# Graph neural network with three attention layers over dense edge-count tables

A Trainium2 kernel in raw Bass, and a series of changes to it. Each change is traced through the code, then its result is given.

The class `Queues` keeps one instruction list per engine; `op` puts waits on the given tokens in front of an instruction and lets its completion raise a semaphore, and `barrier` makes engines wait for all counts that semaphores of the current prefix have reached so far. Edge counts are held as fp16 tables in DRAM; in `general_build` DVE builds one-hot tiles, PE counts them into PSUM and ACT stores the result by DMA, with `s_ohm`, `s_mm`, `s_cut` and `s_st` between the three. Each call of `gat` forms the attention terms, splits the exponentials into factors scaled by a global maximum, and stores features as high and low fp16 parts in `Cy` and `Y` for the first two layers. A range flag computed on DVE is loaded by every engine with `value_load`; where it is set, the branch `exact` computes a softmax with its row maximum for 128 destinations at a time. Buffers live on exit stacks, so bytes of a closed stack go to later buffers.

## The inputs

The reference program's inputs, by name, type and shape:

~~~text
x: float32 [3125, 128]
src: int32 [103125]
dst: int32 [103125]
edge_attr_4: float32 [103125, 4]
edge_weight: float32 [103125]
L0_gnn_W1: float32 [128, 128]
L0_gnn_as1: float32 [4, 32]
L0_gnn_ad1: float32 [4, 32]
L0_gnn_b1: float32 [128]
L0_gnn_W2: float32 [128, 128]
L0_gnn_as2: float32 [4, 32]
L0_gnn_ad2: float32 [4, 32]
L0_gnn_b2: float32 [128]
L0_gnn_W3: float32 [128, 512]
L0_gnn_as3: float32 [4, 128]
L0_gnn_ad3: float32 [4, 128]
L0_gnn_b3: float32 [128]
L1_gnn_w1: float32 [128, 512]
L1_gnn_b1: float32 [512]
L1_gnn_w2: float32 [512, 128]
L1_gnn_b2: float32 [128]
L1_gnn_gamma: float32 [128]
L1_gnn_beta: float32 [128]
L2_gnn_Wk: float32 [6, 128, 128]
L2_gnn_bk: float32 [6, 128]
L2_gnn_bias: float32 [128]
L3_gnn_W_edge: float32 [4, 128, 128]
L3_gnn_b_edge: float32 [4, 128]
L3_gnn_W_ih: float32 [384, 128]
L3_gnn_W_hh: float32 [384, 128]
L3_gnn_b_ih: float32 [384]
L3_gnn_b_hh: float32 [384]
~~~

## The kernel

This version passes the check below. Parts that the changes do not touch are left out, as marked.

~~~python
from contextlib import ExitStack
import concourse.bass as bass
from concourse import mybir
from concourse.alu_op_type import AluOpType as ALU
F32 = mybir.dt.float32
F16 = mybir.dt.float16
BF16 = mybir.dt.bfloat16
I32 = mybir.dt.int32
ACT = mybir.ActivationFunctionType
AX = mybir.AxisListType.X
N = 3125
NB = 25
NP = NB * 128
E = 103125
EC = 808
EP = EC * 128
SLACK = 384
D = 128
H = 4
NT = 7
BIG = -3.0e38
SC = 4096.0
GR = 2
GRG = 4
NW = 13
NXT = 49
GEN = [128, 128, 128, 128, 128, 128, 32]
LNEPS = 1e-5
def tile_w(j):
    return min(512, NP - 512 * j)
class Queues:
    def __init__(self, nc, ctx):
        self.nc, self.ctx = nc, ctx
        self.q = {e: [] for e in ("pe", "dve", "act", "pool", "sp")}
        self.n = {}
        self.sem = {}
        self.own = {}
        self.pre = ""
        self.flag = {}
        self.per = {}
        self.it = None
    def _sem(self, name):
        if name not in self.sem:
            self.sem[name] = self.ctx.enter_context(self.nc.semaphore(f"s_{name}"))
            self.n[name] = 0
            self.own[name] = self.pre
        return self.sem[name]
    def wait(self, e, *tokens):
        most = {}
        flat = list(tokens)
        while flat:
            t = flat.pop(0)
            if isinstance(t, list):
                flat = t + flat
            elif t is not None:
                most[t[0]] = max(t[1], most.get(t[0], 0))
        for name, v in most.items():
            self.q[e].append(lambda eng, name=name, v=v: eng.wait_ge(
                self.sem[name], self.it * self.per[name] + v if name in self.per else v))
    def op(self, e, fn, *tokens):
        self.wait(e, *tokens)
        name = self.pre + e
        s = self._sem(name)
        self.n[name] += 1
        self.q[e].append(lambda eng: fn(eng).then_inc(s, 1))
        return (name, self.n[name])
    def raw(self, e, fn, *tokens):
        self.wait(e, *tokens)
        self.q[e].append(fn)
    def dma(self, e, sem, out, in_, *tokens):
        sem = self.pre + sem
        s = self._sem(sem)
        self.wait(e, *tokens)
        self.n[sem] += 16
        get = lambda a: a() if callable(a) else a
        self.q[e].append(lambda eng: eng.dma_start(get(out), get(in_)).then_inc(s, 16))
        return (sem, self.n[sem])
    def now(self):
        return [(k, v) for k, v in self.n.items() if v and self.own[k] == self.pre]
    def barrier(self, engines=None):
        now = self.now()
        for e in engines or self.q:
            self.wait(e, now)
    def general(self, build, pre="g_", flag="edges"):
        now = self.now()
        outer, self.q = self.q, {e: [] for e in self.q}
        for e in self.q:
            self.wait(e, now)
        was, self.pre = self.pre, pre
        build()
# ... lines 91 to 93 left out
        def branch(e):
            def emit(eng):
                with eng.If(self.flag[flag, e] != 0):
                    for fn in inner[e]:
                        fn(eng)
            return emit
        for e in self.q:
            self.q[e].append(branch(e))
    def loop(self, count, pre, engines, build):
        now = self.now()
# ... lines 104 to 110 left out
        def run(e):
            def emit(eng):
                self.per = turn
                with eng.Fori(0, count) as it:
                    self.it = it
                    for fn in inner[e]:
                        fn(eng)
                self.per = {}
            return emit
        def after(name, v):
            return lambda eng: eng.wait_ge(self.sem[name], v)
        for e in self.q:
            if e in engines:
                self.wait(e, now)
                self.q[e].append(run(e))
            else:
                for k, v in turn.items():
                    self.q[e].append(after(k, v * count))
    def emit(self, e, eng):
        for fn in self.q[e]:
            fn(eng)
def gnn_kernel(nc, x, src, dst, bnd, attr, ew,
               W1, as1, ad1, b1, W2, as2, ad2, b2, W3, as3, ad3, b3,
# ... lines 134 to 136 left out
    P = Queues(nc, ctx)
# ... lines 138 to 142 left out
    def sb(name, shape, dt=F32, c=ctx):
        return c.enter_context(nc.sbuf_tensor(name, shape, dt))
    def dram(name, shape, dt):
        return nc.dram_tensor(name, shape, dt).ap()
    AT = [dram(f"AT{j}", (128, 4 * NB, tile_w(j)), F16) for j in range(NT)]
    AC = dram("AC", (NB, 128, NP), F16)
    AT2 = [dram(f"ATL{j}", (128, 4 * NB, tile_w(j)), F16) for j in range(NT)]
    AC2 = dram("ACL", (NB, 128, NP), F16)
    KT_D = dram("KTAB", (EP + SLACK, 4), F32)
    WS_D = dram("WSUM", (NW * 256,), F32)
    PS = ctx.enter_context(nc.psum_tensor("PS", [128, 8, 512], F32))
    PST = PS[:, 4:8, :].bitcast(F16)
    ident = sb("ident", [128, 128])
    identh = sb("identh", [128, 128], F16)
    io_i = sb("io_i", [128, 400], I32)
    ioh = sb("ioh", [128, 400], F16)
    iof = sb("iof", [128, 128])
    thr_i = sb("thr_i", [128, NW], I32)
    thr = sb("thr", [128, NW])
    thr25 = sb("thr25", [128, NW])
    thr100 = sb("thr100", [128, NW])
    epst = sb("epst", [128, 1])
    xr = sb("xr", [128, NB, D])
    net = sb("net", [128, 2 * NB])
    wmin = sb("wmin", [128, 4])
    flag = sb("flag", [128, 5])
    flag_i = sb("flag_i", [128, 2], I32)
    range_i = sb("range_i", [128, 3], I32)
    c0 = pool(lambda g: g.memset(ident[:], 1.0))
    t_id = pool(lambda g: g.affine_select(out=ident[:], in_=ident[:], compare_op=ALU.is_equal, fill=0.0,
                                          base=0, pattern=[[-1, 128]], channel_multiplier=1), c0)
    t_io = pool(lambda g: g.iota(io_i[:], pattern=[[1, 400]], base=0, channel_multiplier=0))
    t_th = pool(lambda g: g.iota(thr_i[:], pattern=[[256, NW]], base=0, channel_multiplier=GR))
    t_ep = dve(lambda v: v.memset(epst[:], LNEPS))
    t_idh = dve(lambda v: v.tensor_copy(identh[:], ident[:]), t_id)
    t_ioh = dve(lambda v: v.tensor_copy(ioh[:], io_i[:]), t_io)
    t_iof = dve(lambda v: v.tensor_copy(iof[:], io_i[:, 0:128]), t_io)
    t_thr = dve(lambda v: v.tensor_copy(thr[:], thr_i[:]), t_th)
    t_25 = dve(lambda v: v.tensor_scalar(thr25[:], thr[:], 25.0, None, ALU.mult), t_thr)
    t_100 = dve(lambda v: v.tensor_scalar(thr100[:], thr[:], 100.0, None, ALU.mult), t_thr)
# ... lines 183 to 187 left out
    KW = sb("KW", [128, NW, 3, 128], F32, pa)
    pb = ExitStack()
    ewt = sb("ewt", [128, EC], F32, pb)
    dst_i = sb("dst_i", [128, EC], I32, pb)
    src_i = sb("src_i", [128, EC], I32, pb)
    dsn_i = sb("dsn_i", [128, EC], I32, pb)
    att = sb("att", [128, EC, 4], F32, pb)
    mx = sb("mx", [128, EC], F32, pb)
    ne = sb("ne", [128, EC, 3], F32, pb)
    tt = sb("tt", [128, EC], F32, pb)
    di = sb("di", [128, EC], I32, pb)
    df = sb("df", [128, EC], F32, pb)
    k4 = sb("k4", [128, EC, 4], F32, pb)
    tail = sb("tail", [128, 3, 4], F32, pb)
    bb_i = sb("bb_i", [128, EC], I32, pb)
    bb = sb("bb", [128, EC], F32, pb)
    scr = sb("scr", [128, EC], F32, pb)
    nbt = sb("nbt", [128, NW], F32, pb)
    c0f = sb("c0f", [128, NW], F32, pb)
    c0i = sb("c0i", [128, NW], I32, pb)
    drow = sb("drow", [128, NW, 128], I32, pb)
    drf = sb("drf", [128, NW, 128], F32, pb)
    sf = sb("sf", [128, NW], F32, pb)
    si = sb("si", [128, NW], I32, pb)
    win = sb("win", [128, NW, 128, 4], F32, pb)
    win2 = sb("win2", [128, NW, 3, 128], F32, pb)
# ... lines 214 to 231 left out
    def gather(sem, o, tab, ix, *w):
        s = P._sem(sem)
        P.wait("pool", *w)
        P.n[sem] += 16
        P.q["pool"].append(lambda g: g.indirect_dma_start(
            out=o, out_offset=None, in_=tab,
            in_offset=bass.IndirectOffsetOnAxis(ap=ix, axis=0)).then_inc(s, 16))
        return (sem, P.n[sem])
# ... lines 240 to 295 left out
    def load_flag(name, tile, col, *w):
        def emit_on(e):
            def emit(eng):
                P.flag[name, e] = eng.value_load(tile[0:1, col:col + 1], min_val=0, max_val=1)
            return emit
        for e in P.q:
            P.raw(e, emit_on(e), *w)
# ... lines 303 to 326 left out
    ST = [sb(f"ST{i}", [128, 5 * NB, 256], F16, pc) for i in range(2)]
    OM = [sb(f"OM{i}", [128, GR, 5 * NB], F16, pc) for i in range(6)]
    OL = [sb(f"OL{i}", [128, 128], F16, pc) for i in range(6)]
    WS = [sb(f"WS{i}", [128, 128], BF16, pc) for i in range(16)]
    HT = [sb(f"HT{i}", [128, 8, NB], BF16, pc) for i in range(2)]
    WH = [sb(f"WH{i}", [128, 8, 3, NB], BF16, pc) for i in range(3)]
    NG = NP // GR
    NBT = EC // 8
# ... lines 335 to 349 left out
    def deg_sum(i):
        for c in range(8):
            t_we[i] = pe(lambda p, c=c: p.matmul(
                PS[:, 3, 0:3 * NB], WS[8 * (i % 2) + c][:], WH[i % 3][:, c].rearrange("p a h -> p (a h)"),
                start=(i == 0 and c == 0), stop=(i == NBT - 1 and c == 7)), t_ws[i, c], t_ws[i, "w"])
# ... lines 355 to 398 left out
    def general_build():
        q = ExitStack()
        nx = EC + NB
        kall = sb("kall", [128, nx, 4], F32, q)
        kxi = sb("kxi", [128, 2, NB], I32, q)
        gbk = sb("gbk", [128, 3], F32, q)
        gst = sb("gst", [128, 3], F32, q)
        KD = sb("KD", [128, NXT, 3], F32, q)
        OG = sb("OG", [128, NXT, 628], F16, q)
# ... lines 408 to 411 left out
        dpl = sb("dpl", [128, 2, EC], F32, q)
        dpi = sb("dpi", [128, 2, EC], I32, q)
        t = sp("kall", kall[:, 0:EC, :].rearrange("p i c -> p (i c)"), KT_D[0:EP, :].rearrange("(p i) c -> p (i c)", p=128))
        pool(lambda g: g.iota(kxi[:, 0, :], pattern=[[128 * 25 + 1, NB]], base=0, channel_multiplier=25))
# ... lines 416 to 426 left out
        for j in range(NT):
            if not GEN[j]:
                continue
            s_ohm, s_mm, s_cut, s_st = (P._sem(f"g_{n}{j}") for n in ("ohm", "mm", "cut", "st"))
            dve(lambda v, j=j: v.memset(gbk[:, 0:1], 400.0 * 128 * j))
            dve(lambda v, j=j: v.memset(gbk[:, 1:2], 100.0 * 128 * j))
            def hot(v, j=j, s_ohm=s_ohm, s_mm=s_mm, s_cut=s_cut, s_st=s_st):
                with v.Fori(0, GEN[j]) as g:
                    v.memset(tot[:], 0.0)
                    with v.Fori(0, nx // NXT) as b:
                        v.drain()
                        v.tensor_tensor(KD[:], kall[:, bass.ds(b * NXT, NXT), 0:3],
                                        gbk[:].unsqueeze(1).broadcast_to([128, NXT, 3]), ALU.subtract)
                        v.drain()
                        for c in range(NXT):
                            v.tensor_scalar(OG[:, c, 0:400], ioh[:, 0:400], KD[:, c, 0:1], None, ALU.is_equal)
                            v.tensor_scalar(OG[:, c, 400:500], ioh[:, 0:100], KD[:, c, 1:2], None, ALU.is_equal)
                            v.tensor_scalar(OG[:, c, 500:628], ioh[:, 0:128], KD[:, c, 2:3], None, ALU.is_equal)
                        v.drain()
                        v.sem_inc(s_ohm, 1)
                        v.wait_ge(s_mm, g * (nx // NXT) + b + 1)
                        v.tensor_tensor(tot[:], tot[:], PS[:, 0, 0:500], ALU.add)
                    v.drain()
                    v.wait_ge(s_st, g * 64 + 1)
                    v.tensor_copy(dc(part[:, 0, 0:400]), tot[:, 0:400].rearrange("p (d c) -> p d c", d=GRG))
                    v.tensor_copy(dc(part[:, 0, 400:500]), tot[:, 400:500].rearrange("p (d c) -> p d c", d=GRG))
                    v.drain()
                    for a, b in ((0, 400), (400, 500)):
                        v.tensor_tensor(dc(part[:, 1, a:b]), tot[:, a:b].rearrange("p (d c) -> p d c", d=GRG),
                                        dc(part[:, 0, a:b]), ALU.subtract)
                    v.tensor_tensor(gbk[:], gbk[:], gst[:], ALU.add)
                    v.drain()
                    v.sem_inc(s_cut, 1)
            def count(p, j=j, s_ohm=s_ohm, s_mm=s_mm):
                with p.Fori(0, GEN[j]) as g:
                    with p.Fori(0, nx // NXT) as b:
                        p.wait_ge(s_ohm, g * (nx // NXT) + b + 1)
                        for c in range(NXT):
                            mm = p.matmul(PS[:, 0, 0:500], OG[:, c, 500:628], OG[:, c, 0:500],
                                          start=(c == 0), stop=(c == NXT - 1))
                        mm.then_inc(s_mm, 1)
            def store(a, j=j, s_cut=s_cut, s_st=s_st):
                a.sem_inc(s_st, 1)
                with a.Fori(0, GEN[j]) as g:
                    a.wait_ge(s_cut, g + 1)
                    for i, (ta, tc) in enumerate(((AT[j], AC), (AT2[j], AC2))):
                        a.dma_start(ta[:, :, bass.ds(g * GRG, GRG)],
                                    part[:, i, 0:400].rearrange("p (c d) -> p c d", d=GRG)).then_inc(s_st, 16)
                        a.dma_start(tc[:, :, bass.ds(g * GRG + 512 * j, GRG)].rearrange("h l d -> l h d"),
                                    part[:, i, 400:500].rearrange("p (c d) -> p c d", d=GRG)).then_inc(s_st, 16)
                    a.wait_ge(s_st, g * 64 + 65)
            P.barrier()
            P.raw("dve", hot)
            P.raw("pe", count)
            P.raw("act", store)
            s_j = P._sem(f"g_end{j}")
            P.n[f"g_end{j}"] += 1
            P.raw("act", lambda a, s_j=s_j: a.sem_inc(s_j, 1))
            P.barrier()
        t = sp("kall", dpi[:, 0, :], dst[0:EP].rearrange("(p i) -> p i", p=128))
        t1 = dve(lambda v: v.tensor_scalar(dpi[:, 1, :], dpi[:, 0, :], 7, None, ALU.logical_shift_right), t)
        t1 = dve(lambda v: v.tensor_copy(dpl[:, 1, :], dpi[:, 1, :]), t1)
        t1 = dve(lambda v: v.tensor_scalar(dpi[:, 0, :], dpi[:, 0, :], 127, None, ALU.bitwise_and), t1)
        dve(lambda v: v.tensor_copy(dpl[:, 0, :], dpi[:, 0, :]), t1)
        dve(lambda v: v.memset(net[:, NB:2 * NB], 0.0))
        def into():
            for c in range(8):
                col = lambda a, c=c: a[:, bass.ds(P.it * 8 + c, 1)]
                dve(lambda v, c=c, col=col: v.tensor_tensor(
                    wsd[:, c, :], iof[:], col(dpl[:, 0, :]).broadcast_to([128, 128]), ALU.is_equal))
                t = dve(lambda v, c=c, col=col: v.tensor_tensor(
                    wsh[:, c, :], iof[:, 0:NB], col(dpl[:, 1, :]).broadcast_to([128, NB]), ALU.is_equal))
                t = dve(lambda v, c=c, col=col: v.tensor_tensor(
                    wsh[:, c, :], wsh[:, c, :], col(kall[:, 0:EC, 3]).broadcast_to([128, NB]), ALU.mult), t)
                tm = pe(lambda p, c=c: p.matmul(PS[:, 0, 0:NB], wsd[:, c, :], wsh[:, c, :],
                                                start=(c == 0), stop=(c == 7)), t)
            dve(lambda v: v.tensor_tensor(net[:, NB:2 * NB], net[:, NB:2 * NB], PS[:, 0, 0:NB], ALU.add), tm)
# ... lines 504 to 509 left out
    def to_cols(rows, dst_T, *w):
        last = {}
        for j in range(NT):
            for q in range(tile_w(j) // 128):
                t = pe(lambda p, j=j, q=q: p.transpose(PS[:, j % 4, 128 * q:128 * q + 128],
                                                       rows[:, 4 * j + q, :], ident[:]),
                       *w, last.get(j - 4))
            last[j] = act(lambda s, j=j: s.copy(dst_T[:, 512 * j:512 * j + tile_w(j)],
                                                PS[:, j % 4, 0:tile_w(j)]), t)
        return last[NT - 1]
    def layernorm(rows, t1, t2, *w):
        m, r = t2[:, 0, :], t2[:, 1, :]
        bc = lambda a: a.unsqueeze(2).broadcast_to([128, NB, D])
        t = dve(lambda v: v.tensor_reduce(m, rows[:], AX, ALU.add), *w)
        t = dve(lambda v: v.tensor_scalar(m, m, 1.0 / D, None, ALU.mult), t)
        t = dve(lambda v: v.tensor_tensor(rows[:], rows[:], bc(m), ALU.subtract), t)
        t = act(lambda s: s.square(t1[:], rows[:]), t)
        t = dve(lambda v: v.tensor_reduce(r, t1[:], AX, ALU.add), t)
        t = act(lambda s: s.activation(r, r, ACT.Sqrt, bias=epst[:], scale=1.0 / D), t)
        t = dve(lambda v: v.reciprocal(r, r), t)
        return dve(lambda v: v.tensor_tensor(rows[:], rows[:], bc(r), ALU.mult), t)
    to_cols(xr, hA)
    P.barrier()
    SMAX = 16384.0
    STEP = 2.0 ** 60
    def gat(l, hin, hout, W, a_s, a_d, bias):
        last = l == 3
        C = 128 if last else 32
        C1 = C + 1
        F = H * C
        g = ExitStack()
        Wt = sb(f"W{l}", [128, F + 8], F32, g)
        bcol = sb(f"bc{l}", [128, 128 if last else 1], F32, g)
        acol = sb(f"ac{l}", [128, NB, 8], F32, g)
        rows = sb(f"ro{l}", [128, NB, 128], F32, g)
        red = sb(f"re{l}", [128, 16], F32, g)
        G = sb(f"G{l}", [128, 16], F32, g)
        rng = sb(f"rn{l}", [128, 8], F32, g)
        rng_i = range_i[:, l - 1:l]
        m = ExitStack()
        if last:
            y = sb("y3", [128, NB, H, C1], F32, m)
        else:
            Y = sb(f"Y{l}", [128, NB, H, 4 * C1], F16, m)
            Cy = sb(f"Cy{l}", [128, NB, 2, H, C1], F16, m)
            nega = sb(f"na{l}", [128, NB, 4], F32, m)
            a60 = sb(f"a6{l}", [128, NB, 4], F32, m)
            qd = sb(f"qd{l}", [128, NB, 4], F32, m)
        brow = sb(f"br{l}", [128, H, NP], F32, m)
        w1 = sb(f"w1{l}", [128, NB, 4], F32, m)
        w0 = sb(f"w0{l}", [128, NB, 4], F32, m)
# ... lines 561 to 564 left out
        dif = sb(f"df{l}", [128, NB, 4], F32, u)
        if not last:
            xp = sb(f"xp{l}", [128, NB, H, C], F32, u)
            xk = sb(f"xk{l}", [128, NB, H], F32, u)
            yf = [sb(f"yf{l}{i}", [128, NB, H, C1], F32, u) for i in range(2)]
            xa = yf[0][:, :, :, 0:C]
        if last:
# ... lines 572 to 577 left out
        for s in range(2):
            t1 = dve(lambda v, s=s: v.tensor_tensor(tmp[:], Wt[:, 0:F], ab[:, s, :], ALU.mult), t)
            t = dve(lambda v, s=s: v.tensor_reduce(Wt[:, F + 4 * s:F + 4 * s + 4],
                                                   tmp.rearrange("p (h c) -> p h c", h=H), AX, ALU.add), t1)
        t_wa = t
        t_wr = dve(lambda v: v.tensor_copy(
# ... lines 584 to 590 left out
        else:
# ... lines 592 to 602 left out
            t_xp = e[j]
        t1 = dve(lambda v: v.tensor_reduce(red[:, 0:4], acol[:, :, 0:4].rearrange("p k h -> p h k"), AX, ALU.max),
                 t_ac)
        na = dif if last else nega
        t = dve(lambda v: v.tensor_scalar(na[:], acol[:, :, 0:4], -1.0, None, ALU.mult), t_ac)
        t = dve(lambda v: v.tensor_reduce(red[:, 4:8], na.rearrange("p k h -> p h k"), AX, ALU.max), t)
        nred = 8
        if not last:
            nred = 12
            t = act(lambda s: s.activation(xa, xp[:], ACT.Abs), t_xp)
            t = dve(lambda v: v.tensor_reduce(xk[:], xa, AX, ALU.max), t)
            t = dve(lambda v: v.tensor_reduce(red[:, 8:12], xk.rearrange("p k h -> p h k"), AX, ALU.max), t)
        t_G = pool(lambda q: q.partition_all_reduce(G[:, 0:nred], red[:, 0:nred], 128, bass.bass_isa.ReduceOp.max),
                   t, t1)
        t = dve(lambda v: v.tensor_tensor(rng[:, 0:4], G[:, 0:4], G[:, 4:8], ALU.add), t_G)
        t = dve(lambda v: v.tensor_scalar(rng[:, 0:4], rng[:, 0:4], 80.0 if last else 12.0, None, ALU.is_gt), t)
        t = dve(lambda v: v.tensor_reduce(rng[:, 4:5], rng[:, 0:4], AX, ALU.max), t)
        t = dve(lambda v: v.tensor_tensor(rng[:, 4:5], rng[:, 4:5], flag[:, 3:4], ALU.max), t)
        t_fl = dve(lambda v: v.tensor_copy(rng_i, rng[:, 4:5]), t)
        bh = lambda a: a.unsqueeze(1).broadcast_to([128, NB, 4])
        t = dve(lambda v: v.tensor_tensor(dif[:], acol[:, :, 0:4], bh(G[:, 0:4]), ALU.subtract), t_G)
        t = dve(lambda v: v.tensor_scalar(dif[:], dif[:], -80.0, None, ALU.max), t)
        t_w1 = act(lambda s: s.activation(w1[:], dif[:], ACT.Exp, scale=0.8 if last else 1.0), t)
        t_w0 = act(lambda s: s.activation(w0[:], dif[:], ACT.Exp, scale=0.2), t)
        eb = {}
        n = 0
        for h in range(H):
            for j in range(NT):
                wd = tile_w(j)
                cs = slice(512 * j, 512 * j + wd)
                b = 4 + n % 4
                t = pe(lambda p, h=h, cs=cs, b=b, wd=wd: p.matmul(
                    PS[:, b, 0:wd], wrep[:, h, :], hin[:, cs], start=True, stop=True), t_wr, eb.get(n - 4))
                if last:
                    eb[n] = dve(lambda v, h=h, cs=cs, b=b, wd=wd: v.tensor_scalar(
                        brow[:, h, cs], PS[:, b, 0:wd], G[:, h:h + 1], 0.0, ALU.add, ALU.max), t, t_G)
                elif n % 2:
                    eb[n] = dve(lambda v, h=h, cs=cs, b=b, wd=wd: v.tensor_copy(brow[:, h, cs], PS[:, b, 0:wd]), t)
                else:
# ... lines 642 to 648 left out
        if last:
            e = {}
            for k in range(NB):
                t = pe(lambda p, k=k: p.matmul(PS[:, 1 + k % 3, :], hin[:, 128 * k:128 * k + 128], Wt[:, 0:F],
                                               start=True, stop=True), t_wa, e.get(k - 3))
                e[k] = dve(lambda v, k=k: v.tensor_tensor(
                    y[:, k, :, 0:C], PS[:, 1 + k % 3, :].rearrange("p (h c) -> p h c", h=H),
                    w0[:, k, :].unsqueeze(2).broadcast_to([128, H, C]), ALU.mult), t, t_w0)
            t_y = [e[NB - 1], act(lambda s: s.copy(y[:, :, :, C], w0[:]), t_w0)]
        else:
            t = dve(lambda v: v.tensor_tensor(qd[:], acol[:, :, 4:8], bh(G[:, 0:4]), ALU.add), t_G)
            t = dve(lambda v: v.tensor_scalar(qd[:], qd[:], 0.0, None, ALU.max), t)
            t_qd = act(lambda s: s.activation(qd[:], qd[:], ACT.Exp, scale=-0.8), t)
            t_60 = dve(lambda v: v.tensor_scalar(a60[:], acol[:, :, 0:4], STEP, None, ALU.mult))
            t = dve(lambda v: v.tensor_scalar(G[:, 8:12], G[:, 8:12], 1e-30, None, ALU.max))
            t = dve(lambda v: v.reciprocal(red[:, 8:12], G[:, 8:12]), t)
            t = dve(lambda v: v.tensor_scalar(red[:, 8:12], red[:, 8:12], SMAX, None, ALU.mult), t)
            t_y = []
            t_fx = None
            for i, (w, tw) in enumerate(((w0, t_w0), (w1, t_w1))):
                t1 = act(lambda s, w=w, i=i: s.mul(yf[i][:, :, :, C], w[:], SMAX), tw)
                t2 = dve(lambda v, w=w, i=i: v.tensor_tensor(w[:], w[:], bh(red[:, 8:12]), ALU.mult), t, t1)
                t2 = dve(lambda v, w=w, i=i: v.tensor_tensor(yf[i][:, :, :, 0:C], xp[:], bc(w[:], C), ALU.mult), t2)
                hi, lo = (Cy[:, :, 0], Cy[:, :, 1]) if i == 0 else (Y[:, :, :, 0:C1], Y[:, :, :, C1:2 * C1])
                t2 = act(lambda s, i=i, hi=hi: s.copy(hi, yf[i][:]), t1, t2)
                t3 = dve(lambda v, i=i, hi=hi, lo=lo: v.tensor_tensor(lo, yf[i][:], hi, ALU.subtract), t2)
                t_y.append(t3)
                if i == 0:
                    t_y.append(act(lambda s: s.mul(Y[:, :, :, 2 * C1:3 * C1], Cy[:, :, 0], -1.0), t2))
                    t_y.append(pool(lambda q: q.tensor_scalar(Y[:, :, :, 3 * C1:4 * C1], Cy[:, :, 1], -1.0, None,
                                                              ALU.mult), t3))
        P.barrier()
        u.close()
        ring = sb(f"cr{l}", [128, 30, 512], F16, m)
        if last:
            NM = 6
            Mb = [hout[:, 512 * i:512 * i + 512] for i in range(NM)]
            rc = sb("rc3", [128, 4], F32, m)
        else:
            NM = 8
            Mb = [sb(f"Mb{l}{i}", [128, 512], F16, m) for i in range(NM)]
            Sg = [sb(f"Sg{l}{i}", [128, 512], F16, m) for i in range(4)]
            ev = hout[:, 0:96 * C1].rearrange("p (d c) -> p d c", d=4)
            sa = sb(f"sa{l}", [128, 4, 8, C1], F32, m)
            sc = sb(f"sc{l}", [128, 4, 4, C1], F32, m)
            rc = sb(f"rc{l}", [128, 4, 4], F32, m)
        n = ns = 0
# ... lines 696 to 698 left out
        def drain(j, t):
            nb = tile_w(j) // 128
            if last:
                for d in range(nb):
                    for s in range(2):
                        t1 = dve(lambda v, d=d, s=s: v.reciprocal(
                            rc[:, 2 * s:2 * s + 2],
                            PS[:, 2 * d + s, 0:2 * C1].rearrange("p (h c) -> p h c", h=2)[:, :, C]), t, b_free.get("rc"))
                    for h in range(H):
                        src_ = PS[:, 2 * d + h // 2, C1 * (h % 2):C1 * (h % 2) + C]
                        o = rows[:, 4 * j + d, :]
                        if h == 0:
                            t1 = dve(lambda v, o=o, src_=src_, h=h: v.tensor_scalar(
                                o, src_, rc[:, h:h + 1], None, ALU.mult), t1)
                        else:
                            t1 = dve(lambda v, o=o, src_=src_, h=h: v.scalar_tensor_tensor(
                                out=o, in0=src_, scalar=rc[:, h:h + 1], in1=o, op0=ALU.mult, op1=ALU.add), t1)
                    b_free[2 * d] = b_free[2 * d + 1] = b_free["rc"] = t1
                return
            tv = []
            for d in range(nb):
                b_free[2 * d + 1] = act(lambda s, d=d: s.copy(ev[:, d, 12 * C1:24 * C1], PS[:, 2 * d + 1, 0:12 * C1]),
                                        t, b_free.get("ev"))
                b_free[2 * d] = dve(lambda v, d=d: v.tensor_copy(ev[:, d, 0:12 * C1], PS[:, 2 * d, 0:12 * C1]),
                                    t, b_free.get("ev"))
                tv += [b_free[2 * d], b_free[2 * d + 1]]
            mv = ev[:, 0:nb, 0:16 * C1].rearrange("p d (g s c) -> p d g s c", s=2, c=C1)
            cv = ev[:, 0:nb, 16 * C1:24 * C1].rearrange("p d (s h c) -> p d s h c", s=2, c=C1)
            mg = sa[:, 0:nb].rearrange("p d (h g) c -> p d h g c", g=2)
            scv = sc[:, 0:nb]
            qv = qd[:, 4 * j:4 * j + nb, :].unsqueeze(3).broadcast_to([128, nb, 4, C1])
            xm = G[:, 8:12].unsqueeze(1).broadcast_to([128, nb, 4])
            for d in range(nb):
                t1 = pool(lambda q, d=d: q.tensor_tensor(sa[:, d], mv[:, d, :, 0, :], mv[:, d, :, 1, :], ALU.add),
                          tv, b_free.get("hr"))
                t2 = pool(lambda q, d=d: q.tensor_tensor(scv[:, d], cv[:, d, 0], cv[:, d, 1], ALU.add))
            b_free["ev"] = t2
            for d in range(nb):
                t2 = pool(lambda q, d=d: q.tensor_tensor(scv[:, d], scv[:, d], mg[:, d, :, 1, :], ALU.add), t1, t2)
            t2 = pool(lambda q: q.tensor_tensor(scv, scv, qv, ALU.mult), t2)
            for d in range(nb):
                t3 = pool(lambda q, d=d: q.tensor_tensor(scv[:, d], scv[:, d], mg[:, d, :, 0, :], ALU.add), t2)
            t1 = dve(lambda v: v.reciprocal(rc[:, 0:nb], sc[:, 0:nb, :, C]), t3)
            t1 = dve(lambda v: v.tensor_tensor(rc[:, 0:nb], rc[:, 0:nb], xm, ALU.mult), t1)
            b_free["hr"] = pool(lambda q: q.tensor_tensor(
                rows[:, 4 * j:4 * j + nb, :].rearrange("p d (h c) -> p d h c", h=4), sc[:, 0:nb, :, 0:C],
                rc[:, 0:nb].unsqueeze(3).broadcast_to([128, nb, 4, C]), ALU.mult), t1)
# ... lines 746 to 806 left out
        def exact():
            q = ExitStack()
            xq = sb(f"xq{l}", [128, NB, F], F32, q)
            arow = sb(f"aw{l}", [128, H, NP], F32, q)
            wq = sb(f"wq{l}", [128, H, 128], F32, q)
            SG = sb(f"sg{l}", [128, NB, 128], F16, q)
            ct = sb(f"ct{l}", [128, NP], F32, q)
            T = hout
            U = sb(f"U{l}", [128, NP], F32, q)
            cur = sb(f"cu{l}", [128, 8], F32, q)
            sm = sb(f"sm{l}", [128, 4], F32, q)
            def zeros():
                zer = SG.rearrange("p a b -> p (a b)")
                t = dve(lambda v: v.memset(zer, 0.0))
                for k in range(NB):
                    sp("z", AC2[k], zer, t)
# ... lines 823 to 825 left out
            for h in range(H):
                for j in range(NT):
                    cs = slice(512 * j, 512 * j + tile_w(j))
                    t1 = pe(lambda p, h=h, j=j, cs=cs: p.matmul(PS[:, 0, 0:tile_w(j)], wq[:, h, :], hin[:, cs],
                                                                start=True, stop=True), t, e)
                    e = dve(lambda v, h=h, j=j, cs=cs: v.tensor_copy(arow[:, h, cs], PS[:, 0, 0:tile_w(j)]), t1)
            for k in range(NB):
                t1 = pe(lambda p, k=k: p.matmul(PS[:, 0, 0:F], hin[:, 128 * k:128 * k + 128], Wt[:, 0:F],
                                                start=True, stop=True), e)
                e = dve(lambda v, k=k: v.tensor_copy(xq[:, k, :], PS[:, 0, 0:F]), t1)
            def block():
                at = lambda tab: lambda: tab[:, :, bass.ds(P.it * 128, 128)].rearrange("h l d -> l h d")
                e = None
                for i, tab in enumerate((AC, AC2)):
# ... lines 840 to 842 left out
                            PST[:, c // 8, 128 * (c % 8):128 * (c % 8) + 128], SG[:, c, :], identh[:]), t, e)
                    pv = PST.rearrange("p b c -> p (b c)")[:, 0:NP]
                    if i == 0:
                        e = dve(lambda v, pv=pv: v.tensor_copy(ct[:], pv), t1)
                    else:
                        e = dve(lambda v, pv=pv: v.tensor_tensor(ct[:], ct[:], pv, ALU.add), t1, e)
                t_cu = dve(lambda v: v.tensor_copy(
                    cur[:].unsqueeze(1), acol[:, bass.ds(P.it, 1), :]))
                end = None
                for h in range(H):
                    b = cur[:, 4 + h:5 + h]
                    t_mk = dve(lambda v: v.tensor_scalar(U[:], ct[:], 0.0, BIG, ALU.is_equal, ALU.mult), e, end)
                    t = dve(lambda v, h=h: v.tensor_tensor(T[:], U[:], arow[:, h, :], ALU.add), t_mk, t_cu, end)
                    t = dve(lambda v: v.tensor_reduce(sm[:, 0:1], T[:], AX, ALU.max), t)
                    t = dve(lambda v, b=b: v.tensor_tensor(sm[:, 0:1], sm[:, 0:1], b, ALU.add), t)
                    tm = dve(lambda v: v.scalar_tensor_tensor(
                        out=sm[:, 1:2], in0=sm[:, 0:1], scalar=0.2, in1=sm[:, 0:1], op0=ALU.mult, op1=ALU.max), t)
                    t = dve(lambda v, h=h, b=b: v.tensor_scalar(T[:], arow[:, h, :], b, None, ALU.add), tm)
                    t = dve(lambda v: v.scalar_tensor_tensor(
                        out=T[:], in0=T[:], scalar=0.2, in1=T[:], op0=ALU.mult, op1=ALU.max), t)
                    t = dve(lambda v: v.tensor_scalar(T[:], T[:], sm[:, 1:2], 0.0, ALU.subtract, ALU.min), t)
                    t = act(lambda s: s.activation(T[:], T[:], ACT.Exp), t)
                    t_p = dve(lambda v: v.tensor_tensor(T[:], T[:], ct[:], ALU.mult), t)
                    t = dve(lambda v: v.tensor_reduce(sm[:, 2:3], T[:], AX, ALU.add), t_p)
                    t_r = dve(lambda v: v.reciprocal(sm[:, 3:4], sm[:, 2:3]), t)
                    ec = {}
                    for j in range(NT):
                        for d in range(tile_w(j) // 128):
                            t = pe(lambda p, j=j, d=d: p.transpose(
                                PS[:, j % 2, 128 * d:128 * d + 128], T[:, 512 * j + 128 * d:512 * j + 128 * d + 128],
                                ident[:]), t_p, ec.get(j - 2))
                        ec[j] = act(lambda s, j=j: s.copy(U[:, 512 * j:512 * j + tile_w(j)],
                                                          PS[:, j % 2, 0:tile_w(j)]), t)
                    for k in range(NB):
                        t = pe(lambda p, k=k, h=h: p.matmul(
                            PS[:, 2, 0:C], U[:, 128 * k:128 * k + 128], xq[:, k, C * h:C * h + C],
                            start=(k == 0), stop=(k == NB - 1)), ec[NT - 1], end)
                    if last and h:
                        end = dve(lambda v: v.scalar_tensor_tensor(
                            out=rows[:, bass.ds(P.it, 1), :], in0=PS[:, 2, 0:C].unsqueeze(1), scalar=sm[:, 3:4],
                            in1=rows[:, bass.ds(P.it, 1), :], op0=ALU.mult, op1=ALU.add), t, t_r)
                    else:
                        end = dve(lambda v, h=h: v.tensor_scalar(
                            rows[:, bass.ds(P.it, 1), 0 if last else C * h:C if last else C * h + C],
                            PS[:, 2, 0:C].unsqueeze(1), sm[:, 3:4], None, ALU.mult), t, t_r)
            P.loop(NB, f"b{l}_", ("pe", "dve", "act"), block)
            q.close()
        load_flag(f"range{l}", rng_i, 0, t_fl)
        P.general(exact, f"x{l}_", f"range{l}")
        if not last:
            lastj = {}
            for j in range(NT):
# ... lines 895 to 913 left out
    def split(rows, hi, lo, *w):
        t = act(lambda s: s.mul(hi[:], rows[:], SC), *w)
        return dve(lambda v: v.scalar_tensor_tensor(out=lo[:], in0=rows[:], scalar=SC, in1=hi[:],
                                                    op0=ALU.mult, op1=ALU.subtract), t)
# ... lines 918 to 947 left out
    def rest1():
        t = None
        for k in range(NB):
            tc = sp("cf", Cf[0][:], AC2[k], t)
            for part in (hh[0], hl[0]):
                for j in range(NT):
                    t = pe(lambda p, k=k, j=j, part=part: p.matmul(
                        PS[:, j, 0:tile_w(j)], part[:, k, :], Cf[0][:, 512 * j:512 * j + tile_w(j)],
                        start=False, stop=True, skip_group_check=True), tc)
# ... lines 957 to 1115 left out
                def rest3(step=step, j=j, ty=ty, wd=wd, ubank=ubank, sh=sh, sl=sl, ab=Ab[(n + 1) % 3]):
                    ta = sp("ab", ab[:, :, 0:wd], AT2[j][:, NB * ty:NB * ty + NB, :])
                    for k in range(NB):
                        for part in (sh, sl):
                            pe(lambda p, k=k, part=part: p.matmul(
                                PS[:, ubank, 0:wd], part[:, k, :], ab[:, k, 0:wd],
                                start=False, stop=True, skip_group_check=True), ta)
                        if step == 0:
                            pe(lambda p, k=k: p.matmul(
                                PS[0:4, 7, 0:wd], sel[:, ty, :], ab[:, k, 0:wd],
                                start=False, stop=True, skip_group_check=True), ta)
# ... lines 1127 to 1191 left out
    t = sp("out", out[128 * (NB - 1):N, :], xr[0:N - 128 * (NB - 1), NB - 1, :])
    P.wait("sp", t)
    q.close()
    pd.close()
    block = ctx.enter_context(nc.Block())
    @block.sync
    def _(eng):
        P.emit("sp", eng)
    @block.gpsimd
    def _(eng):
        P.emit("pool", eng)
    @block.scalar
    def _(eng):
        P.emit("act", eng)
    @block.vector
    def _(eng):
        P.emit("dve", eng)
    @block.tensor
    def _(eng):
        P.emit("pe", eng)
    ctx.close()
_INS = ["x", "src", "dst", "bnd", "edge_attr_4", "edge_weight",
# ... lines 1214 to 1221 left out
    def pad(v, fill):
        o = np.full((EP,) + v.shape[1:], fill, v.dtype)
        o[:E] = v
        return o
# ... lines 1226 to 1234 left out
def kernel(**inputs):
# ... lines 1236 to 1240 left out
    for name in _INS:
        arrays[f"in_{name}"] = a[name]
        args.append(nc.dram_tensor(f"in_{name}", a[name].shape, mybir.dt.from_np(a[name].dtype),
                                   kind="ExternalInput").ap())
    args.append(nc.dram_tensor("out_0", (N, D), F32, kind="ExternalOutput").ap())
# ... lines 1246 to 1249 left out
~~~

## The check

Each version is built for the chip and then run in the instruction-level simulator with its race detector on. The run must end, and the outputs must be finite and agree with the reference within bounds. A version can fail by a data race (a PSUM bank conflict among them), a semaphore race, a deadlock, NaN or inf, wrong values, a read of memory that it has not written, or a refusal by the build. The simulator fills memory that was never written with NaN and refuses most reads of bytes that still belong to an earlier tile.

## Change 1, to the kernel above

~~~diff
--- before.py
+++ after.py
@@ -46,16 +46,13 @@
             self.own[name] = self.pre
         return self.sem[name]
     def wait(self, e, *tokens):
-        most = {}
-        flat = list(tokens)
-        while flat:
-            t = flat.pop(0)
+        for t in tokens:
+            if t is None:
+                continue
             if isinstance(t, list):
-                flat = t + flat
-            elif t is not None:
-                most[t[0]] = max(t[1], most.get(t[0], 0))
-        for name, v in most.items():
-            self.q[e].append(lambda eng, name=name, v=v: eng.wait_ge(
+                self.wait(e, *t)
+                continue
+            self.q[e].append(lambda eng, name=t[0], v=t[1]: eng.wait_ge(
                 self.sem[name], self.it * self.per[name] + v if name in self.per else v))
     def op(self, e, fn, *tokens):
         self.wait(e, *tokens)
@@ -167,7 +164,6 @@
     wmin = sb("wmin", [128, 4])
     flag = sb("flag", [128, 5])
     flag_i = sb("flag_i", [128, 2], I32)
-    range_i = sb("range_i", [128, 3], I32)
     c0 = pool(lambda g: g.memset(ident[:], 1.0))
     t_id = pool(lambda g: g.affine_select(out=ident[:], in_=ident[:], compare_op=ALU.is_equal, fill=0.0,
                                           base=0, pattern=[[-1, 128]], channel_multiplier=1), c0)
@@ -447,7 +443,7 @@
                         v.wait_ge(s_mm, g * (nx // NXT) + b + 1)
                         v.tensor_tensor(tot[:], tot[:], PS[:, 0, 0:500], ALU.add)
                     v.drain()
-                    v.wait_ge(s_st, g * 64 + 1)
+                    v.wait_ge(s_st, g * 64)
                     v.tensor_copy(dc(part[:, 0, 0:400]), tot[:, 0:400].rearrange("p (d c) -> p d c", d=GRG))
                     v.tensor_copy(dc(part[:, 0, 400:500]), tot[:, 400:500].rearrange("p (d c) -> p d c", d=GRG))
                     v.drain()
@@ -466,7 +462,6 @@
                                           start=(c == 0), stop=(c == NXT - 1))
                         mm.then_inc(s_mm, 1)
             def store(a, j=j, s_cut=s_cut, s_st=s_st):
-                a.sem_inc(s_st, 1)
                 with a.Fori(0, GEN[j]) as g:
                     a.wait_ge(s_cut, g + 1)
                     for i, (ta, tc) in enumerate(((AT[j], AC), (AT2[j], AC2))):
@@ -474,7 +469,7 @@
                                     part[:, i, 0:400].rearrange("p (c d) -> p c d", d=GRG)).then_inc(s_st, 16)
                         a.dma_start(tc[:, :, bass.ds(g * GRG + 512 * j, GRG)].rearrange("h l d -> l h d"),
                                     part[:, i, 400:500].rearrange("p (c d) -> p c d", d=GRG)).then_inc(s_st, 16)
-                    a.wait_ge(s_st, g * 64 + 65)
+                    a.wait_ge(s_st, g * 64 + 64)
             P.barrier()
             P.raw("dve", hot)
             P.raw("pe", count)
@@ -545,7 +540,7 @@
         red = sb(f"re{l}", [128, 16], F32, g)
         G = sb(f"G{l}", [128, 16], F32, g)
         rng = sb(f"rn{l}", [128, 8], F32, g)
-        rng_i = range_i[:, l - 1:l]
+        rng_i = sb(f"ri{l}", [128, 1], I32, g)
         m = ExitStack()
         if last:
             y = sb("y3", [128, NB, H, C1], F32, m)
@@ -618,7 +613,7 @@
         t = dve(lambda v: v.tensor_scalar(rng[:, 0:4], rng[:, 0:4], 80.0 if last else 12.0, None, ALU.is_gt), t)
         t = dve(lambda v: v.tensor_reduce(rng[:, 4:5], rng[:, 0:4], AX, ALU.max), t)
         t = dve(lambda v: v.tensor_tensor(rng[:, 4:5], rng[:, 4:5], flag[:, 3:4], ALU.max), t)
-        t_fl = dve(lambda v: v.tensor_copy(rng_i, rng[:, 4:5]), t)
+        t_fl = dve(lambda v: v.tensor_copy(rng_i[:], rng[:, 4:5]), t)
         bh = lambda a: a.unsqueeze(1).broadcast_to([128, NB, 4])
         t = dve(lambda v: v.tensor_tensor(dif[:], acol[:, :, 0:4], bh(G[:, 0:4]), ALU.subtract), t_G)
         t = dve(lambda v: v.tensor_scalar(dif[:], dif[:], -80.0, None, ALU.max), t)
@@ -674,7 +669,7 @@
                 t3 = dve(lambda v, i=i, hi=hi, lo=lo: v.tensor_tensor(lo, yf[i][:], hi, ALU.subtract), t2)
                 t_y.append(t3)
                 if i == 0:
-                    t_y.append(act(lambda s: s.mul(Y[:, :, :, 2 * C1:3 * C1], Cy[:, :, 0], -1.0), t2))
+                    t_y.append(act(lambda s: s.mul(Y[:, :, :, 2 * C1:3 * C1], Cy[:, :, 0], -1.0)))
                     t_y.append(pool(lambda q: q.tensor_scalar(Y[:, :, :, 3 * C1:4 * C1], Cy[:, :, 1], -1.0, None,
                                                               ALU.mult), t3))
         P.barrier()
@@ -852,8 +847,8 @@
                 for h in range(H):
                     b = cur[:, 4 + h:5 + h]
                     t_mk = dve(lambda v: v.tensor_scalar(U[:], ct[:], 0.0, BIG, ALU.is_equal, ALU.mult), e, end)
-                    t = dve(lambda v, h=h: v.tensor_tensor(T[:], U[:], arow[:, h, :], ALU.add), t_mk, t_cu, end)
-                    t = dve(lambda v: v.tensor_reduce(sm[:, 0:1], T[:], AX, ALU.max), t)
+                    t = dve(lambda v, h=h: v.tensor_tensor_reduce(
+                        T[:], U[:], arow[:, h, :], 1.0, BIG, ALU.add, ALU.max, sm[:, 0:1]), t_mk, t_cu, end)
                     t = dve(lambda v, b=b: v.tensor_tensor(sm[:, 0:1], sm[:, 0:1], b, ALU.add), t)
                     tm = dve(lambda v: v.scalar_tensor_tensor(
                         out=sm[:, 1:2], in0=sm[:, 0:1], scalar=0.2, in1=sm[:, 0:1], op0=ALU.mult, op1=ALU.max), t)
@@ -862,9 +857,9 @@
                         out=T[:], in0=T[:], scalar=0.2, in1=T[:], op0=ALU.mult, op1=ALU.max), t)
                     t = dve(lambda v: v.tensor_scalar(T[:], T[:], sm[:, 1:2], 0.0, ALU.subtract, ALU.min), t)
                     t = act(lambda s: s.activation(T[:], T[:], ACT.Exp), t)
-                    t_p = dve(lambda v: v.tensor_tensor(T[:], T[:], ct[:], ALU.mult), t)
-                    t = dve(lambda v: v.tensor_reduce(sm[:, 2:3], T[:], AX, ALU.add), t_p)
-                    t_r = dve(lambda v: v.reciprocal(sm[:, 3:4], sm[:, 2:3]), t)
+                    t_p = dve(lambda v: v.tensor_tensor_reduce(
+                        T[:], T[:], ct[:], 1.0, 0.0, ALU.mult, ALU.add, sm[:, 2:3]), t)
+                    t_r = dve(lambda v: v.reciprocal(sm[:, 3:4], sm[:, 2:3]), t_p)
                     ec = {}
                     for j in range(NT):
                         for d in range(tile_w(j) // 128):
~~~

The change unmerges `wait`, allocates the range flag per layer, drops the initial count of `s_st`, removes `t2` from the negated copy into `Y`, and fuses two pairs of vector operations in `exact`. Two things are to be checked: whether every engine's `value_load` of `ri{l}` precedes any reuse of its bytes, and whether the scalar engine's write of `Cy[:, :, 0]` is complete before `s.mul` reads it.

`load_flag` queues each `value_load` through `P.raw`, which appends the function without `then_inc` and returns no token. Each of the five loads waits for `t_fl`, but nothing counts the load itself, so neither `P.now()` nor a barrier made from it includes it. `ri{l}` now lies in `g`, the layer's own stack, so here another engine's write that takes over its bytes is held for a load only where it awaits, directly or through other engines, a later counted operation of the loading engine. That is a fault, but `load_flag` stands in `gat` behind the construction of `Y`, so the second place is met first.

There, in layer 1 with `i == 0`, `hi` is `Cy[:, :, 0]`. ACT's `s.copy(hi, yf[i][:])` writes 25 × 132 fp16 values per partition and yields `t2`. The next ACT entry is `s.mul(Y[:, :, :, 2 * C1:3 * C1], Cy[:, :, 0], -1.0)`, now without a token, so no wait for the copy's increment precedes it. Only issue order is left, and the Trainium skill ("ScalarE: Activation LUTs") states that back-to-back ACTIVATEs overlap. The multiply reads `Cy1` unsynchronised with its write.

Verdict: it fails with a data race.

Result: the version failed with a data race.

~~~text
RaceCondition: Single-core race (core 0)
READ(Cy1) without proper synchronization with prior op WRITE(Cy1) which is Activation instruction #861, but this READ is only synchronized with Activation instructions through #860.
Prior Instruction I-19986 : ACT TensorCopy wait:S[s_dve]>=5017 out=[dt.float16@Cy1_set:[[6600, 128], [264, 25], [1, 132]]] in=[dt.float32@yf10_set:[[3300, 128], [1, 3300]]]  update:S[s_act]++1
Current Instruction I-19987 : ACT Activation out=[dt.float16@Y1_set+66:[[13200, 128], [132, 100], [1, 33]]] in=[dt.float16@Cy1_set:[[6600, 128], [264, 25], [1, 132]], 0, -1, 0] func=ActivationFunctionType.Identity  update:S[s_act]++1
~~~

## Change 2, to the kernel above

~~~diff
--- before.py
+++ after.py
@@ -447,7 +447,7 @@
                         v.wait_ge(s_mm, g * (nx // NXT) + b + 1)
                         v.tensor_tensor(tot[:], tot[:], PS[:, 0, 0:500], ALU.add)
                     v.drain()
-                    v.wait_ge(s_st, g * 64 + 1)
+                    v.wait_ge(s_st, g * 64)
                     v.tensor_copy(dc(part[:, 0, 0:400]), tot[:, 0:400].rearrange("p (d c) -> p d c", d=GRG))
                     v.tensor_copy(dc(part[:, 0, 400:500]), tot[:, 400:500].rearrange("p (d c) -> p d c", d=GRG))
                     v.drain()
@@ -466,7 +466,6 @@
                                           start=(c == 0), stop=(c == NXT - 1))
                         mm.then_inc(s_mm, 1)
             def store(a, j=j, s_cut=s_cut, s_st=s_st):
-                a.sem_inc(s_st, 1)
                 with a.Fori(0, GEN[j]) as g:
                     a.wait_ge(s_cut, g + 1)
                     for i, (ta, tc) in enumerate(((AT[j], AC), (AT2[j], AC2))):
@@ -474,7 +473,7 @@
                                     part[:, i, 0:400].rearrange("p (c d) -> p c d", d=GRG)).then_inc(s_st, 16)
                         a.dma_start(tc[:, :, bass.ds(g * GRG + 512 * j, GRG)].rearrange("h l d -> l h d"),
                                     part[:, i, 400:500].rearrange("p (c d) -> p c d", d=GRG)).then_inc(s_st, 16)
-                    a.wait_ge(s_st, g * 64 + 65)
+                    a.wait_ge(s_st, g * 64 + 64)
             P.barrier()
             P.raw("dve", hot)
             P.raw("pe", count)
~~~

The change removes the single increment of `s_st` ahead of the loop in `store` and lowers the waits on it in `hot` and `store` by one. Two things are to be checked: whether the wait in `hot` holds back each rewrite of `part` until the previous pass's four DMAs have landed, and whether `hot` may write `part` in the first pass with `s_st` at zero.

In pass `g`, `store` waits for `s_cut` at `g + 1` and then issues four DMAs out of `part`, two for each `i`, each adding 16 to `s_st`. One pass is worth 64. When `hot` waits for `g * 64`, only passes 0 to `g - 1` can have been issued, because pass `g` needs the `v.sem_inc(s_cut, 1)` that follows the rewrite. The count thus reaches `g * 64` only when all 4`g` DMAs have given their full 16, which the Trainium skill ("DMA: Bandwidth & Descriptors") equates with all data landed. `store` ends each pass on `g * 64 + 64`, the same total.

In pass 0 the awaited value is zero, so `hot` proceeds and its increment of `s_cut` releases `store`; no circle forms. `s_st` is a separate semaphore for each `j`. ACT passes the wait for the last pass's 64 × `GEN[j]` before `a.sem_inc(s_j, 1)`, and the closing `P.barrier()` makes DVE wait for `g_end{j}`. When the next `j` starts, no DMA still reads `part`.

Verdict: it passes the check.

Result: the version passed the check.

## Change 3, on top of change 2

~~~diff
--- before.py
+++ after.py
@@ -617,7 +617,7 @@
         t = dve(lambda v: v.tensor_scalar(rng[:, 0:4], rng[:, 0:4], 80.0 if last else 12.0, None, ALU.is_gt), t)
         t = dve(lambda v: v.tensor_reduce(rng[:, 4:5], rng[:, 0:4], AX, ALU.max), t)
         t = dve(lambda v: v.tensor_tensor(rng[:, 4:5], rng[:, 4:5], flag[:, 3:4], ALU.max), t)
-        t_fl = dve(lambda v: v.tensor_copy(rng_i, rng[:, 4:5]), t)
+        t_fl = dve(lambda v: v.tensor_copy(rng_i[:], rng[:, 4:5]), t)
         bh = lambda a: a.unsqueeze(1).broadcast_to([128, NB, 4])
         t = dve(lambda v: v.tensor_tensor(dif[:], acol[:, :, 0:4], bh(G[:, 0:4]), ALU.subtract), t_G)
         t = dve(lambda v: v.tensor_scalar(dif[:], dif[:], -80.0, None, ALU.max), t)
@@ -673,7 +673,7 @@
                 t3 = dve(lambda v, i=i, hi=hi, lo=lo: v.tensor_tensor(lo, yf[i][:], hi, ALU.subtract), t2)
                 t_y.append(t3)
                 if i == 0:
-                    t_y.append(act(lambda s: s.mul(Y[:, :, :, 2 * C1:3 * C1], Cy[:, :, 0], -1.0), t2))
+                    t_y.append(act(lambda s: s.mul(Y[:, :, :, 2 * C1:3 * C1], Cy[:, :, 0], -1.0)))
                     t_y.append(pool(lambda q: q.tensor_scalar(Y[:, :, :, 3 * C1:4 * C1], Cy[:, :, 1], -1.0, None,
                                                               ALU.mult), t3))
         P.barrier()
@@ -851,8 +851,8 @@
                 for h in range(H):
                     b = cur[:, 4 + h:5 + h]
                     t_mk = dve(lambda v: v.tensor_scalar(U[:], ct[:], 0.0, BIG, ALU.is_equal, ALU.mult), e, end)
-                    t = dve(lambda v, h=h: v.tensor_tensor(T[:], U[:], arow[:, h, :], ALU.add), t_mk, t_cu, end)
-                    t = dve(lambda v: v.tensor_reduce(sm[:, 0:1], T[:], AX, ALU.max), t)
+                    t = dve(lambda v, h=h: v.tensor_tensor_reduce(
+                        T[:], U[:], arow[:, h, :], 1.0, BIG, ALU.add, ALU.max, sm[:, 0:1]), t_mk, t_cu, end)
                     t = dve(lambda v, b=b: v.tensor_tensor(sm[:, 0:1], sm[:, 0:1], b, ALU.add), t)
                     tm = dve(lambda v: v.scalar_tensor_tensor(
                         out=sm[:, 1:2], in0=sm[:, 0:1], scalar=0.2, in1=sm[:, 0:1], op0=ALU.mult, op1=ALU.max), t)
~~~

The change indexes `rng_i` with `[:]`, issues the negated copy from `Cy` into `Y` without the token `t2`, and fuses the masked add and maximum in `exact` into one `tensor_tensor_reduce`. Two things are to be checked: whether the fused instruction puts the row maximum of `U` plus `arow` in `sm[:, 0:1]`, and whether `Cy[:, :, 0]` is fully written before `s.mul` reads it.

The fused instruction waits for `t_mk`, `t_cu` and `end`, reads `U[:]` and `arow[:, h, :]`, adds them, and takes the maximum from `BIG` into `sm[:, 0:1]`. `U` is 0 where `ct` counts an edge and -3.0e38 elsewhere, so the start value never exceeds an edge's term. The addition of `b` waits for the fused token, and `T` is next rewritten from `arow`. The row maximum is right. `rng_i[:]` names the same column as `rng_i`.

For `Cy`, take layer 1 with `i == 0`. ACT gets `s.copy(hi, yf[i][:])`, where `hi` is `Cy[:, :, 0]`: 25 × 132 fp16 values per partition, with token `t2`. DVE's subtraction into `lo` waits for `t2`. The next ACT entry, `s.mul(Y[:, :, :, 2 * C1:3 * C1], Cy[:, :, 0], -1.0)`, has lost that token, and `op` therefore puts no wait before it. Standing on the same queue does not suffice: the Trainium skill ("VectorE: DVE Perf Modes") reports stale same-engine reads after writes without a semaphore, ScalarE included. The read of `Cy1` races with the copy.

Verdict: it fails with a data race.

Result: the version failed with a data race.

~~~text
RaceCondition: Single-core race (core 0)
READ(Cy1) without proper synchronization with prior op WRITE(Cy1) which is Activation instruction #861, but this READ is only synchronized with Activation instructions through #860.
Prior Instruction I-19645 : ACT TensorCopy wait:S[s_dve]>=5017 out=[dt.float16@Cy1_set:[[6600, 128], [264, 25], [1, 132]]] in=[dt.float32@yf10_set:[[3300, 128], [1, 3300]]]  update:S[s_act]++1
Current Instruction I-19646 : ACT Activation out=[dt.float16@Y1_set+66:[[13200, 128], [132, 100], [1, 33]]] in=[dt.float16@Cy1_set:[[6600, 128], [264, 25], [1, 132]], 0, -1, 0] func=ActivationFunctionType.Identity  update:S[s_act]++1
~~~
